# A change to a kernel

A Trainium2 kernel in Tile. Each change is traced through the code before it is run; then its result is given, and at the end why.

## The inputs

From the reference program:

~~~python
kernel_name = 'mk_seq_preln_d2_jaxref_r8_7569d6'
~~~

The reference program's inputs, by name, type and shape:

~~~text
L0_attn_x: float32 [4, 512, 256]
L0_attn_slope_rate: float32 [16, 1, 1]
L0_attn_W_qkvu: float32 [1024, 256]
L0_attn_W_out: float32 [256, 256]
L0_ffn_SU_ug: float32 [256]
L0_ffn_SU_dp: float32 [1024]
L0_ffn_Wscale_ug: float32 [2048]
L0_ffn_Wscale_dp: float32 [256]
L0_ffn_W_up: float32 [1024, 256]
L0_ffn_W_gate: float32 [1024, 256]
L0_ffn_W_down: float32 [256, 1024]
L1_attn_Wq: float32 [256, 256]
L1_attn_Wk: float32 [64, 256]
L1_attn_Wv: float32 [64, 256]
L1_attn_Wo: float32 [256, 256]
L1_ffn_ln_w: float32 [256]
L1_ffn_ff_ln_w: float32 [256]
L1_ffn_wq: float32 [256, 2048]
L1_ffn_wk: float32 [256, 512]
L1_ffn_wv: float32 [256, 512]
L1_ffn_wo: float32 [2048, 256]
L1_ffn_wg: float32 [256, 16]
L1_ffn_w1: float32 [16, 256, 256]
L1_ffn_w3: float32 [16, 256, 256]
L1_ffn_w2: float32 [16, 256, 256]
~~~

## The kernel

This version passes the check below. Parts that the changes do not touch are left out, as marked.

~~~python
from contextlib import ExitStack
import numpy as np
import concourse.bass as bass
import concourse.tile as tile
from concourse import mybir
from concourse._compat import with_exitstack
from concourse.masks import make_identity
F32 = mybir.dt.float32
AF = mybir.ActivationFunctionType
ALU = mybir.AluOpType
AX = mybir.AxisListType
P = 128
B = 4
S = 512
D = 256
NT = S // P
KC = D // P
EPS_LN = 1e-5
EPS_LIN = 1e-6
EPS_RMS = 1e-5
TOP_K = 4
NEXP = 16
C_COLS = {}
# ... lines 24 to 39 left out
C_N = _at
S_COLS = {}
# ... lines 42 to 51 left out
):
    S_COLS[_name] = slice(_at, _at + _n)
    _at += _n
S_N = _at
R_NAMES = ("q3", "kcos3", "ksin3", "qcos4", "qsin4", "kcos4", "ksin4")
@with_exitstack
def kernel_body(
    ctx: ExitStack,
    tc: tile.TileContext,
    x: bass.AP,
    consts: bass.AP,
    rope: bass.AP,
    small: bass.AP,
    w_qk: bass.AP,
    w_vu: bass.AP,
    w_lo: bass.AP,
    w_ug: bass.AP,
    w_dn: bass.AP,
    w_q3: bass.AP,
    w_kv3: bass.AP,
    w_o3: bass.AP,
    w_q4: bass.AP,
    w_k4: bass.AP,
    w_v4: bass.AP,
    w_o4: bass.AP,
    w_g: bass.AP,
    w_exp: bass.AP,
    out: bass.AP,
):
    nc = tc.nc
    xv = x.rearrange("b (t p) d -> (b t) p d", p=P)
    ov = out.rearrange("b (t p) d -> (b t) p d", p=P)
    cp = ctx.enter_context(tc.tile_pool(name="const", bufs=1))
    xp = ctx.enter_context(tc.tile_pool(name="resid", bufs=1))
    stat = ctx.enter_context(tc.tile_pool(name="stat", bufs=4))
    early = ExitStack()
    common = early.enter_context(tc.tile_pool(name="common", bufs=2, side="right"))
    pool_of = {}
    def open_psum(stack, name):
        pool_of["ps"] = stack.enter_context(
            tc.tile_pool(name=name, bufs=2, space=bass.MemoryType.PSUM)
        )
    open_psum(early, "ps")
    def psum2(name):
        return pool_of["ps"].tile([P, 2, 512], F32, tag="wide", bufs=2, name=name)
    def psum1(name):
        return pool_of["ps"].tile([P, 512], F32, tag="one", bufs=4, name=name)
    xt = [xp.tile([P, D], F32, tag=f"x{i}", name=f"x{i}") for i in range(B * NT)]
    cst = cp.tile([P, C_N], F32, tag="cst", name="cst")
    sml = cp.tile([P, S_N], F32, tag="sml", name="sml")
    for i in range(NT):
        nc.sync.dma_start(out=xt[i], in_=xv[i])
    nc.scalar.dma_start(out=cst, in_=consts)
    nc.scalar.dma_start(out=sml, in_=small)
    ident = cp.tile([P, P], F32, tag="ident", name="ident")
    make_identity(nc, ident)
    eps_ln = cp.tile([P, 1], F32, tag="eps_ln", name="eps_ln")
    nc.gpsimd.memset(eps_ln, EPS_LN)
    eps_lin = cp.tile([P, 1], F32, tag="eps_lin", name="eps_lin")
    nc.gpsimd.memset(eps_lin, EPS_LIN)
    eps_rms = cp.tile([P, 1], F32, tag="eps_rms", name="eps_rms")
    nc.gpsimd.memset(eps_rms, EPS_RMS)
    def C(name):
        return cst[:, C_COLS[name]]
    def SM(name):
        return sml[:, S_COLS[name]]
    w3 = ExitStack()
    wp3 = w3.enter_context(tc.tile_pool(name="w_a1", bufs=1, side="right"))
    wq3 = wp3.tile([P, KC, 512], F32, tag="wq3", name="wq3")
    wkv3 = wp3.tile([P, KC, 320], F32, tag="wkv3", name="wkv3")
    wo3 = wp3.tile([P, 4, D], F32, tag="wo3", name="wo3")
    rtab3 = wp3.tile([P, 3, S], F32, tag="rtab3", name="rtab3")
    tops = [wp3.tile([P, P], F32, tag=f"top{i}", name=f"top{i}") for i in range(2 * NT)]
    for top in tops:
        nc.gpsimd.memset(top, 0.0)
    latest = {}
    def transposed_pair(dst, col, srcs, scale=None):
        pt = psum1("pt").rearrange("p (c n) -> p c n", c=KC)
        for i, src in enumerate(srcs):
            for c in range(KC):
                nc.tensor.transpose(
                    pt[:, c, i * P : (i + 1) * P], src[:, c * P : (c + 1) * P], ident
                )
        if scale is None:
            nc.vector.tensor_copy(dst[:, :, col : col + 2 * P], pt)
        else:
            for c in range(KC):
                nc.vector.tensor_scalar_mul(
                    dst[:, c, col : col + 2 * P], pt[:, c, :], scale[:, c : c + 1]
                )
    def inv_root(var, eps, n, scale=1.0):
        root = stat.tile([P, n], F32, tag="root", name="root")
        latest["root"] = nc.scalar.activation(
            root, var, AF.Sqrt, bias=eps, scale=scale
        )
        inv = stat.tile([P, n], F32, tag="inv", name="inv")
        nc.vector.reciprocal(inv, root)
        return inv
    def layernorm(b, pool, tag, bufs):
        mv = stat.tile([P, NT, 2], F32, tag="mv", name="mv")
        for t in range(NT):
            st = stat.tile([P, 6], F32, tag="bn", name="bn")
            nc.vector.bn_stats(st, xt[b * NT + t])
            nc.vector.bn_aggr(mv[:, t, :], st)
        inv = inv_root(mv[:, :, 1], eps_ln, NT)
        tiles = []
        for t in range(NT):
            xn = pool.tile([P, D], F32, tag=tag, bufs=bufs, name=tag)
            nc.vector.tensor_scalar(
                xn, xt[b * NT + t], mv[:, t, 0:1], inv[:, t : t + 1],
                ALU.subtract, ALU.mult,
            )
            tiles.append(xn)
        return tiles
    def layernorm_T(b):
        tiles = layernorm(b, common, "xn", 6)
        xnT = common.tile([P, KC, S], F32, tag="xnT", name="xnT")
        for t in range(0, NT, 2):
            transposed_pair(xnT, t * P, tiles[t : t + 2])
        return xnT
    def project(dst, w, cols, srcT, tok):
        n = w.shape[1]
        for c in range(n):
            nc.tensor.matmul(
                dst, lhsT=w[:, c, cols], rhs=srcT[:, c, tok],
                start=(c == 0), stop=(c == n - 1),
            )
    def project_tok(dst, srcT, tok, w, cols, chunks=None):
        chunks = list(range(w.shape[1])) if chunks is None else chunks
        for i, c in enumerate(chunks):
            nc.tensor.matmul(
                dst, lhsT=srcT[:, i, tok], rhs=w[:, c, cols],
                start=(i == 0), stop=(i == len(chunks) - 1),
            )
    def tok(t):
        return slice(t * P, (t + 1) * P)
    with ExitStack() as l0:
        wp = l0.enter_context(tc.tile_pool(name="w_l0", bufs=1))
        wqk = wp.tile([P, KC, 512], F32, tag="wqk", name="wqk")
        wvu = wp.tile([P, KC, 512], F32, tag="wvu", name="wvu")
        wlo = wp.tile([P, KC, D], F32, tag="wlo", name="wlo")
        wug = [
            wp.tile([P, KC, 512], F32, tag=f"wug{n}", name=f"wug{n}") for n in range(4)
        ]
        wdn = wp.tile([P, 8, D], F32, tag="wdn", name="wdn")
        wtmp = wp.tile([P, 8, D], F32, tag="wtmp", name="wtmp")
# ... lines 198 to 209 left out
        with ExitStack() as a0:
            ap0 = a0.enter_context(tc.tile_pool(name="a0", bufs=2))
            tb = a0.enter_context(tc.tile_pool(name="a0_tab", bufs=1))
            nst = tb.tile([P, 16], F32, tag="nst", name="nst")
            nc.vector.tensor_scalar_mul(nst, SM("slope_tok"), -1.0)
            nsf = tb.tile([P, 2], F32, tag="nsf", name="nsf")
            nc.vector.tensor_scalar_mul(nsf, SM("slope_feat"), -1.0)
            decay = tb.tile([P, 4, 2, 2, P], F32, tag="decay", name="decay")
# ... lines 218 to 229 left out
            qdec = tb.tile([P, 2, P], F32, tag="qdec", name="qdec")
# ... lines 231 to 234 left out
            kdec = tb.tile([P, 16], F32, tag="kdec", name="kdec")
            nc.scalar.activation(kdec, nst, AF.Exp, scale=C("karr"))
            bdec = tb.tile([P, 2], F32, tag="bdec", name="bdec")
            nc.scalar.activation(bdec, nsf, AF.Exp, scale=float(P))
            for b in range(B):
                xnT = layernorm_T(b)
                qs = ap0.tile([P, 2, S], F32, tag="qs", name="qs")
                ks = ap0.tile([P, 2, S], F32, tag="ks", name="ks")
# ... lines 243 to 250 left out
                q2 = ap0.tile([P, 2, 2, S], F32, tag="q2", name="q2")
# ... lines 252 to 255 left out
                qd = ap0.tile([P, 2, S], F32, tag="qd", name="qd")
# ... lines 257 to 263 left out
                ouT = ap0.tile([P, KC, S], F32, tag="ouT", name="ouT")
                ssq = stat.tile([P, NT], F32, tag="ssq", name="ssq")
                state = None
                ous = []
                for t in range(NT):
                    pv = psum1("pv")
                    project_tok(pv, xnT, tok(t), wvu, slice(0, 512))
                    vu = ap0.tile([P, 512], F32, tag="vu", name="vu", bufs=3)
                    nc.scalar.copy(vu, pv)
                    sm = []
                    for half in range(2):
# ... lines 275 to 284 left out
                        s = ap0.tile([P, 2, 2, 2, P], F32, tag="sm", name="sm", bufs=4)
# ... lines 286 to 312 left out
                    if t < NT - 1:
# ... lines 314 to 318 left out
                        kd = ap0.tile([P, D], F32, tag="kd", name="kd")
# ... lines 320 to 333 left out
                        new = ap0.tile([P, 2, P], F32, tag="state", name="state", bufs=3)
# ... lines 335 to 345 left out
                    junk = common.tile([P, D], F32, tag="junk", name="junk")
# ... lines 347 to 349 left out
                    ou = ap0.tile([P, D], F32, tag="ou", name="ou", bufs=4)
# ... lines 351 to 362 left out
        with ExitStack() as f0:
            fp = f0.enter_context(tc.tile_pool(name="f0", bufs=2))
            su_ug = wp.tile([P, 2], F32, tag="su_ug", name="su_ug")
            nc.vector.tensor_scalar_mul(su_ug, SM("su_ug"), 1.0 / 16.0)
            su_dp = wp.tile([P, 8], F32, tag="su_dp", name="su_dp")
# ... lines 368 to 381 left out
            for h in (1, 2, 4):
# ... lines 383 to 386 left out
                for i, op in ((0, ALU.add), (1, ALU.subtract)):
                    for n in range(4 // h):
                        nc.gpsimd.tensor_tensor(
                            dv[:, n, i], sv[:, n, 0], sv[:, n, 1], op
                        )
                src, dst = dst, src
            wde = wp.tile([P, 8, D], F32, tag="wde", name="wde")
            for a in range(0, 8, 2):
                ph = psum1("phd").rearrange("p (i d) -> p i d", i=2)
                nc.tensor.matmul(
                    ph, lhsT=C("hpos"), rhs=src[:, a : a + 2, :], start=True, stop=True
                )
                for i in range(2):
# ... lines 400 to 404 left out
            for b in range(B):
                xnT = layernorm_T(b)
                hT = fp.tile([P, 8, S], F32, tag="hT", name="hT")
                for m in range(8):
                    pgu = psum2("pgu")
                    for i, col in ((0, 1024 + m * P), (1, m * P)):
                        project(
                            pgu[:, i, :], wug[col // 512],
                            slice(col % 512, col % 512 + P), xnT, slice(0, S),
                        )
                    g = fp.tile([P, S], F32, tag="g", name="g", bufs=3)
                    nc.scalar.activation(
                        g, pgu[:, 0, :], AF.Silu, scale=ws[:, 8 + m : 9 + m]
                    )
                    nc.vector.scalar_tensor_tensor(
# ... lines 420 to 422 left out
                for t in range(NT):
                    py = psum1("py")
                    project_tok(py[:, :D], hT, tok(t), wde, slice(0, D))
                    xi = xt[b * NT + t]
                    nc.vector.tensor_tensor(xi, py[:, :D], xi, ALU.add)
    wp1 = ctx.enter_context(tc.tile_pool(name="w_l1", bufs=1))
    rtab = wp1.tile([P, 4, S], F32, tag="rtab", name="rtab")
    nc.sync.dma_start(out=rtab, in_=rope[:, 3:, :])
    def R(name):
        i = R_NAMES.index(name)
        return rtab3[:, i, :] if i < 3 else rtab[:, i - 3, :]
    wq4 = wp1.tile([P, KC, 2048], F32, tag="wq4", name="wq4")
    wk4 = wp1.tile([P, KC, 512], F32, tag="wk4", name="wk4")
    wv4 = wp1.tile([P, KC, 512], F32, tag="wv4", name="wv4")
    wo4 = wp1.tile([P, 16, D], F32, tag="wo4", name="wo4")
    wg = wp1.tile([P, KC, NEXP], F32, tag="wg", name="wg")
    nc.sync.dma_start(out=wk4, in_=w_k4)
    nc.sync.dma_start(out=wv4, in_=w_v4)
    for c in range(KC):
        nc.sync.dma_start(out=wq4[:, c, :], in_=w_q4[:, c, :])
    nc.sync.dma_start(out=wo4, in_=w_o4)
    nc.sync.dma_start(out=wg, in_=w_g)
    h2 = wp1.tile([P, KC, B * S], F32, tag="h2", name="h2")
    mvs = wp1.tile([P, B * NT, 2], F32, tag="mvs", name="mvs")
    zinv = wp1.tile([P, B * NT], F32, tag="zinv", name="zinv")
    hinv = wp1.tile([P, B * NT], F32, tag="hinv", name="hinv")
    wt = wp1.tile([P, B * NT, NEXP], F32, tag="wt", name="wt")
    parity = [0]
    def next_tops():
        parity[0] ^= 1
        return tops[NT * parity[0] : NT * parity[0] + NT]
    def maxima_T(top, pool):
        pm = psum1("pm")
        for t in range(NT):
            nc.tensor.transpose(pm[:, tok(t)], top[t], ident)
        mT = pool.tile([P, S], F32, tag="mT", name="mT")
        nc.vector.tensor_copy(mT, pm)
        return mT
    def rows(g):
        return slice(32 * g, 32 * g + 32)
    with ExitStack() as a1:
        ap1 = a1.enter_context(tc.tile_pool(name="a1", bufs=2))
        v1s = []
        for i in range(2):
            v1 = ap1.tile([P, NT, 4, 32], F32, tag=f"v1_{i}", bufs=1, name=f"v1_{i}")
            nc.gpsimd.memset(v1, 1.0)
            v1s.append(v1)
        halves = [i + 16 if i < 16 else i for i in range(32)]
        for b in range(B):
            xnT = layernorm_T(b)
            qr = ap1.tile([P, 4, S], F32, tag="qr", name="qr")
            for j in range(4):
                pq = psum1("pq")
                project(pq, wq3, slice(j * P, (j + 1) * P), xnT, slice(0, S))
                nc.vector.tensor_tensor(qr[:, j, :], pq, R("q3"), ALU.mult)
            parts = []
            for i, name in ((0, "kcos3"), (1, "ksin3")):
                pk = psum1("pk3")
                project(pk, wkv3, slice(i * P, (i + 1) * P), xnT, slice(0, S))
                part = ap1.tile([P, S], F32, tag=f"kpart{i}", bufs=1, name=f"kpart{i}")
                nc.vector.tensor_tensor(part, pk, R(name), ALU.mult)
                parts.append(part)
            kr = ap1.tile([P, S], F32, tag="kr", name="kr")
            nc.gpsimd.tensor_tensor(kr, parts[0], parts[1], ALU.add)
            pv = psum1("pv3").rearrange("p (t n) -> p t n", t=NT)
            for t in range(NT):
                project_tok(pv[:, t, :64], xnT, tok(t), wkv3, slice(256, 320))
            v1 = v1s[b % 2]
            for g in range(4):
                nc.vector.tensor_copy(v1[:, :, g, :16], pv[:, :, g * 16 : (g + 1) * 16])
            top = next_tops()
            for t in range(NT):
                for j in range(4):
                    for half in range(2):
                        sc = psum2("sc")
                        for i in range(2):
                            g = 2 * half + i
                            nc.tensor.matmul(
                                sc[:, i, :], lhsT=qr[rows(g), j, tok(t)],
                                rhs=kr[rows(g), :], start=True, stop=True,
                            )
                        nc.vector.tensor_reduce(
                            top[t].rearrange("p (g n) -> p g n", n=32)[
                                :, 2 * half : 2 * half + 2, j
                            ],
                            sc, AX.X, ALU.max,
                        )
            mT = maxima_T(top, ap1)
            aoT = ap1.tile([P, 4, S], F32, tag="aoT", bufs=1, name="aoT")
            for j in range(4):
                oT = psum1("oT")
                for c in range(NT):
                    pTs = []
                    for half in range(2):
                        sT = psum2("sT")
                        for i in range(2):
                            g = 2 * half + i
                            nc.tensor.matmul(
                                sT[:, i, :], lhsT=kr[rows(g), tok(c)],
                                rhs=qr[rows(g), j, :], start=True, stop=False,
                            )
                        for i in range(2):
                            g = 2 * half + i
                            nc.tensor.matmul(
                                sT[:, i, :], lhsT=C("sel")[rows(g), j * P : (j + 1) * P],
                                rhs=mT[rows(g), :], start=False, stop=True,
                            )
                        pT = ap1.tile([P, 2, S], F32, tag="pT", name="pT", bufs=4)
                        nc.scalar.activation(pT, sT, AF.Exp)
                        pTs.append(pT)
                    for g in range(4):
                        nc.tensor.matmul(
                            oT[rows(g), :], lhsT=v1[:, c, g, :],
                            rhs=pTs[g // 2][:, g % 2, :],
                            start=(c == 0), stop=(c == NT - 1),
                        )
                sums = ap1.tile([P, S], F32, tag="sums", bufs=1, name="sums")
                nc.vector.stream_shuffle(sums, oT, halves)
                nc.vector.reciprocal(sums, sums)
                nc.vector.tensor_tensor(aoT[:, j, :], oT, sums, ALU.mult)
            for t in range(NT):
                py = psum1("py")
                project_tok(py[:, :D], aoT, tok(t), wo3, slice(0, D))
                xi = xt[b * NT + t]
                nc.vector.tensor_tensor(xi, py[:, :D], xi, ALU.add)
                st = stat.tile([P, 6], F32, tag="bn", name="bn")
                nc.vector.bn_stats(st, xi)
                nc.vector.bn_aggr(mvs[:, b * NT + t, :], st)
    inv = inv_root(mvs[:, :, 1], eps_ln, B * NT)
    nc.vector.tensor_copy(zinv, inv)
    msq = stat.tile([P, B * NT], F32, tag="msq", name="msq")
    nc.vector.tensor_tensor(msq, zinv, zinv, ALU.mult)
    nc.vector.tensor_tensor(msq, msq, mvs[:, :, 1], ALU.mult)
    inv = inv_root(msq, eps_rms, B * NT)
    nc.vector.tensor_tensor(hinv, inv, zinv, ALU.mult)
    w3.close()
    early.close()
    with ExitStack() as a2:
        a2.enter_context(tc.manual_schedule())
        with tc.issue_after(latest["root"].ins):
            nc.scalar.preload_act_table_set("natural_log_exp_and_others")
        ap2 = a2.enter_context(tc.tile_pool(name="a2", bufs=2))
        psu = a2.enter_context(
            tc.tile_pool(name="ps_a2", bufs=6, space=bass.MemoryType.PSUM)
        )
        def unit(name):
            return psu.tile([P, 512], F32, tag="u", bufs=6, name=name)
        NQ = 2 * B
        NS = 4 * NQ
        hTs, zs, krs, vss, qrs, lots, mTs, oTs, pvs, pend = ({} for _ in range(10))
        def norm_rows(b):
            hTs[b] = ap2.tile([P, KC, S], F32, tag="hT", bufs=2, name="hT")
            hn = []
            for t in range(NT):
                i = b * NT + t
                h = ap2.tile([P, D], F32, tag="hn", bufs=4, name="hn")
                nc.gpsimd.tensor_scalar(
                    h, xt[i], mvs[:, i, 0:1], hinv[:, i : i + 1],
                    ALU.subtract, ALU.mult,
                )
                hn.append(h)
            return hn
        def normed(b):
            zs[b] = ap2.tile([P, NT, D], F32, tag="z", bufs=2, name="z")
            for t in range(NT):
                i = b * NT + t
                nc.gpsimd.tensor_scalar(
                    zs[b][:, t, :], xt[i], mvs[:, i, 0:1], zinv[:, i : i + 1],
                    ALU.subtract, ALU.mult,
                )
        def turn(dst, col, srcs, scale):
            pt = unit("pt").rearrange("p (c n) -> p c n", c=KC)
            for i, src in enumerate(srcs):
                for c in range(KC):
                    nc.tensor.transpose(
                        pt[:, c, i * P : (i + 1) * P], src[:, c * P : (c + 1) * P], ident
                    )
            for c in range(KC):
                nc.vector.tensor_scalar_mul(
                    dst[:, c, col : col + 2 * P], pt[:, c, :], scale[:, c : c + 1]
                )
        def rope_part(w, base, i, hT, cos, sin):
            pr = unit("pr")
            project(pr, w, slice((base + i) * P, (base + i + 1) * P), hT, slice(0, S))
            parts = []
            for name in (cos, sin):
                part = ap2.tile([P, S], F32, tag=f"rope{i}{name[1:]}", bufs=1, name="rope")
                nc.vector.tensor_tensor(part, pr, R(name), ALU.mult)
                parts.append(part)
            return parts
        def rope_join(dst, lo, hi):
            nc.gpsimd.tensor_tensor(dst[:, 0, :], lo[0], hi[1], ALU.subtract)
            nc.gpsimd.tensor_tensor(dst[:, 1, :], hi[0], lo[1], ALU.add)
        def q_lo(s):
            q, j = divmod(s, 4)
            pend[s] = rope_part(
                wq4, 8 * (q % 2) + 2 * j, 0, hTs[q // 2], "qcos4", "qsin4"
            )
        def q_hi(s):
            q, j = divmod(s, 4)
            hi = rope_part(
                wq4, 8 * (q % 2) + 2 * j, 1, hTs[q // 2], "qcos4", "qsin4"
            )
            qr = ap2.tile([P, 2, S], F32, tag="qr4", bufs=6, name="qr4")
            rope_join(qr, pend.pop(s), hi)
            qrs[s] = qr
        def keys_lo(q):
            pend["k"] = rope_part(wk4, 2 * (q % 2), 0, hTs[q // 2], "kcos4", "ksin4")
        def keys_hi(q):
            hi = rope_part(wk4, 2 * (q % 2), 1, hTs[q // 2], "kcos4", "ksin4")
            kr = ap2.tile([P, 2, S], F32, tag="kr4", bufs=3, name="kr4")
            rope_join(kr, pend.pop("k"), hi)
            krs[q] = kr
        def values(q, half):
            if half == 0:
                vss[q] = ap2.tile([P, NT, 256], F32, tag="vs4", bufs=2, name="vs4")
            pv = unit("pv4").rearrange("p (t n) -> p t n", t=2)
            for i in range(2):
                project_tok(
                    pv[:, i, :], hTs[q // 2], tok(2 * half + i), wv4,
                    slice(256 * (q % 2), 256 * (q % 2) + 256),
                )
            nc.scalar.copy(vss[q][:, 2 * half : 2 * half + 2, :], pv)
        def out_proj(s, half):
            q, j = divmod(s, 4)
            py = unit("py4").rearrange("p (t n) -> p t n", t=2)
            for i in range(2):
                project_tok(
                    py[:, i, :], oTs[s], tok(2 * half + i), wo4, slice(0, D),
                    chunks=[8 * (q % 2) + 2 * j, 8 * (q % 2) + 2 * j + 1],
                )
            z = zs[q // 2][:, 2 * half : 2 * half + 2, :]
            nc.vector.tensor_tensor(z, py, z, ALU.add)
        def row_fill(s, ts):
            q, j = divmod(s, 4)
            if j == 0 and ts == (3,):
                for name in ("mx", "nm", "sm"):
                    lots[q, name] = ap2.tile(
# ... lines 661 to 678 left out
            for g in range(4):
                masked = ap2.tile([P, S], F32, tag="masked", bufs=4, name="masked")
# ... lines 681 to 692 left out
            return out
        def row_sums(s, parts):
            q, j = divmod(s, 4)
            for t, g, masked in parts:
                nc.scalar.activation(
                    masked, masked, AF.Exp, bias=lots[q, "nm"][:, t, g, j : j + 1],
                    accum_out=lots[q, "sm"][:, t, g, j : j + 1],
                )
        def row_logs(q):
            ls = stat.tile([P, NT, 4, 4], F32, tag="ls", bufs=2, name="ls")
            nc.scalar.activation(ls, lots[q, "sm"], AF.Ln)
            top = tops4[q % 2]
            nc.gpsimd.tensor_tensor(
                top.rearrange("p t (g n) -> p t g n", n=32)[:, :, :, :4],
                lots[q, "mx"], ls, ALU.add,
            )
        def logs_T(q):
            pm = unit("pm4")
            for t in range(NT):
                nc.tensor.transpose(pm[:, tok(t)], tops4[q % 2][:, t, :], ident)
            mT = ap2.tile([P, S], F32, tag="mT", bufs=1, name="mT")
            nc.vector.tensor_copy(mT, pm)
            mTs[q] = mT
# ... lines 716 to 737 left out
        def col_exp(fill):
            cs, us = fill
            pT = ap2.tile([P, 4, S], F32, tag="pT4", bufs=2, name="pT4")
# ... lines 741 to 743 left out
            for c in cs:
# ... lines 745 to 748 left out
                at += S - c * P
            return cs, pT
        def weigh(s, probs):
            q = s // 4
            cs, pT = probs
            if cs == (0,):
                pvs[s] = [
                    psu.tile([P, 512], F32, tag=f"po{k}", bufs=1, name="po4")
                    for k in range(2)
                ]
            for k in range(2):
                at = 0
                for c in cs:
                    n = S - c * P
                    for g in range(4):
                        nc.tensor.matmul(
                            pvs[s][k][rows(g), c * P :],
                            lhsT=vss[q][:, c, g * 64 + 32 * k : g * 64 + 32 * k + 32],
                            rhs=pT[:, g, at : at + n],
                            start=(c == 0), stop=(cs == (2,)),
                        )
                    at += n
        def weighed(s):
            oT = ap2.tile([P, 2, S], F32, tag="oT4", bufs=1, name="oT4")
            for k in range(2):
                nc.vector.tensor_copy(oT[:, k, :], pvs[s][k])
            del pvs[s]
            oTs[s] = oT
        def route(b):
            z = zs[b]
            st = {}
            def squares():
                ssq = stat.tile([P, NT], F32, tag="ssq", name="ssq")
                for t in range(NT):
                    junk = ap2.tile([P, D], F32, tag="hn", bufs=4, name="junk")
                    nc.scalar.activation(
                        junk, z[:, t, :], AF.Square, accum_out=ssq[:, t : t + 1]
                    )
                v = stat.tile([P, NT], F32, tag="rt_v", name="rt_v")
                nc.vector.tensor_scalar(
                    v, ssq, 1.0 / D, EPS_RMS, ALU.mult, ALU.add
                )
                y = stat.tile([P, NT], F32, tag="rt_y", name="rt_y")
                nc.scalar.activation(y, v, AF.Ln)
                nc.scalar.activation(y, y, AF.Exp, scale=-0.5)
                r = stat.tile([P, NT], F32, tag="rt_r", name="rt_r")
                nc.vector.tensor_tensor(r, y, y, ALU.mult)
                nc.vector.tensor_tensor(r, r, v, ALU.mult)
                nc.vector.tensor_scalar(r, r, -0.5, 1.5, ALU.mult, ALU.add)
                nc.vector.tensor_tensor(r, r, y, ALU.mult)
                st["inv"] = r
            def scale():
                st["hn"] = []
                for t in range(NT):
                    h = ap2.tile([P, D], F32, tag="hn", bufs=4, name="hn")
                    nc.gpsimd.tensor_scalar(
                        h, z[:, t, :], st["inv"][:, t : t + 1], None, ALU.mult
                    )
                    st["hn"].append(h)
            def turn_half(half):
                turn(
                    h2, b * S + 2 * half * P, st["hn"][2 * half : 2 * half + 2],
                    SM("ff_ln_w"),
                )
            def logits():
                pl = unit("pl").rearrange("p (t n) -> p t n", t=NT)
                for t in range(NT):
                    project_tok(
                        pl[:, t, :NEXP], h2, slice(b * S + t * P, b * S + (t + 1) * P),
                        wg, slice(0, NEXP),
                    )
                st["lg"] = ap2.tile([P, NT, NEXP], F32, tag="lg", bufs=1, name="lg")
                nc.vector.tensor_copy(st["lg"], pl[:, :, :NEXP])
                st["rank"] = ap2.tile([P, NT, NEXP], F32, tag="rank", bufs=1, name="rank")
            def residual():
                for t in range(NT):
                    xi = xt[b * NT + t]
                    nc.gpsimd.tensor_tensor(xi, xi, z[:, t, :], ALU.add)
            def ranks(half):
                ts = slice(2 * half, 2 * half + 2)
                shape = [P, 2, NEXP, NEXP]
                lg = st["lg"][:, ts, :]
                mine = lg.unsqueeze(3).to_broadcast(shape)
                other = lg.unsqueeze(2).to_broadcast(shape)
                above = ap2.tile(shape, F32, tag="above", bufs=1, name="above")
                nc.vector.tensor_tensor(above, other, mine, ALU.is_gt)
                same = ap2.tile(shape, F32, tag="same", bufs=1, name="same")
# ... lines 836 to 841 left out
                st["above"] = above
            def count(half):
                nc.vector.tensor_reduce(
                    st["rank"][:, 2 * half : 2 * half + 2, :], st["above"], AX.X, ALU.add
                )
            def gates():
                lg = st["lg"]
                sel = ap2.tile([P, NT, NEXP], F32, tag="selx", bufs=1, name="selx")
                nc.vector.tensor_scalar(sel, st["rank"], float(TOP_K), None, ALU.is_lt)
                mx = stat.tile([P, NT], F32, tag="mx", name="mx")
                nc.vector.tensor_reduce(mx, lg, AX.X, ALU.max)
                ex = ap2.tile([P, NT, NEXP], F32, tag="ex", bufs=1, name="ex")
# ... lines 854 to 858 left out
                den = stat.tile([P, NT], F32, tag="den", name="den")
                nc.vector.tensor_reduce(den, ex, AX.X, ALU.add)
                rden = stat.tile([P, NT], F32, tag="rden", name="rden")
# ... lines 862 to 872 left out
        for i in range(2):
            top = ap2.tile([P, NT, P], F32, tag=f"top4_{i}", bufs=1, name="top4")
# ... lines 875 to 877 left out
        def extra():
            if soon or later:
                (soon or later).pop(0)()
        def fresh(b):
            hn = []
            return [
                lambda: hn.extend(norm_rows(b)),
                lambda: turn(hTs[b], 0, hn[:2], SM("ln_w")),
                lambda: turn(hTs[b], 2 * P, hn[2:], SM("ln_w")),
            ]
        for piece in fresh(0):
# ... lines 889 to 891 left out
        last = None
# ... lines 893 to 951 left out
        for piece in route(B - 1):
            piece()
    with ExitStack() as m1:
        open_psum(m1, "ps_m1")
        ep = m1.enter_context(tc.tile_pool(name="m1", bufs=2))
        wep = m1.enter_context(tc.tile_pool(name="w_exp", bufs=2))
        for e in range(NEXP):
            we = wep.tile([P, 6, D], F32, tag="we", name="we")
            nc.sync.dma_start(out=we, in_=w_exp[e])
            for b in range(B):
# ... lines 962 to 965 left out
                g = ep.tile([P, 2, S], F32, tag="eg", name="eg")
# ... lines 967 to 970 left out
                aT = ep.tile([P, 2, S], F32, tag="aT", name="aT")
# ... lines 972 to 1025 left out
def _chunks(w):
    k, n = w.shape
    return np.ascontiguousarray(w.reshape(k // P, P, n).transpose(1, 0, 2))
def _cols(v):
    return np.asarray(v).reshape(-1, P).T
def _arrays(i):
# ... lines 1032 to 1051 left out
    half = np.where(row < 16, row, (row - 16 + 8) % 16)
    q3 = np.concatenate([(4 * grp + j) * 16 + half for j in range(4)])
# ... lines 1054 to 1076 left out
    wo3 = np.where(np.tile(row < 16, 4)[:, None], a["L1_attn_Wo"].T[o3], np.float32(0))
# ... lines 1078 to 1105 left out
def kernel(**inputs):
# ... lines 1107 to 1110 left out
    for name, a in _arrays(inputs).items():
        a = np.ascontiguousarray(a)
        arrays[f"in_{name}_dram"] = a
        args.append(
            nc.dram_tensor(
# ... lines 1116 to 1118 left out
    args.append(nc.dram_tensor("out_0_dram", (B, S, D), F32, kind="ExternalOutput").ap())
# ... lines 1120 to 1124 left out
~~~

## The check

Each version is built for the chip and then run in the instruction-level simulator with its race detector on. The run must end, and the outputs must be finite and agree with the reference within bounds. A version can fail by a data race, a semaphore race, a deadlock, NaN or inf, wrong values, a read of memory that it has not written, or a refusal by the build. The simulator fills memory that was never written with NaN and refuses most reads of bytes that still belong to an earlier tile. Tile gives a tile its slot at its first write; tiles of one tag take their slots in the order in which the code first writes them, while other ready work may be reordered; a deadlock over slots is found when the kernel is built. The race detector takes semaphore waits and drains, with what follows from them, as order. Queue order serves between TensorE's matmuls and transposes, except in the row-tile case below; on another engine it does not order a compute instruction's write after an earlier compute instruction's read, whatever the distance. It also counts as data races, when nothing orders them, two engines on one PSUM bank and 32-partition quadrant, reads included; two matmuls from different row tiles of one tiling mode into one bank and quadrant; and two Pool instructions in which different Q7 cores both read or both write the same 16 partitions, the cores being counted from each operand's start partition. A wait on an engine's compute instruction covers its earlier compute instructions. Most reads of SBUF or PSUM bytes last written under another tensor's name are refused, padding included.

## Change 1, to the kernel above

~~~diff
--- before.py
+++ after.py
@@ -85,13 +85,14 @@
     xp = ctx.enter_context(tc.tile_pool(name="resid", bufs=1))
     stat = ctx.enter_context(tc.tile_pool(name="stat", bufs=4))
     early = ExitStack()
-    common = early.enter_context(tc.tile_pool(name="common", bufs=2, side="right"))
+    common = early.enter_context(tc.tile_pool(name="common", bufs=2))
     pool_of = {}
     def open_psum(stack, name):
         pool_of["ps"] = stack.enter_context(
             tc.tile_pool(name=name, bufs=2, space=bass.MemoryType.PSUM)
         )
-    open_psum(early, "ps")
+    banks = ExitStack()
+    open_psum(banks, "ps")
     def psum2(name):
         return pool_of["ps"].tile([P, 2, 512], F32, tag="wide", bufs=2, name=name)
     def psum1(name):
@@ -121,6 +122,8 @@
     wkv3 = wp3.tile([P, KC, 320], F32, tag="wkv3", name="wkv3")
     wo3 = wp3.tile([P, 4, D], F32, tag="wo3", name="wo3")
     rtab3 = wp3.tile([P, 3, S], F32, tag="rtab3", name="rtab3")
+    amv = wp3.tile([P, B * NT, 2], F32, tag="amv", name="amv")
+    ainv = wp3.tile([P, B * NT], F32, tag="ainv", name="ainv")
     tops = [wp3.tile([P, P], F32, tag=f"top{i}", name=f"top{i}") for i in range(2 * NT)]
     for top in tops:
         nc.gpsimd.memset(top, 0.0)
@@ -147,6 +150,18 @@
         inv = stat.tile([P, n], F32, tag="inv", name="inv")
         nc.vector.reciprocal(inv, root)
         return inv
+    def inv_root_log(var, eps, n, scale=1.0):
+        v = stat.tile([P, n], F32, tag="rt_v", name="rt_v")
+        nc.vector.tensor_scalar(v, var, scale, eps, ALU.mult, ALU.add)
+        y = stat.tile([P, n], F32, tag="rt_y", name="rt_y")
+        nc.scalar.activation(y, v, AF.Ln)
+        nc.scalar.activation(y, y, AF.Exp, scale=-0.5)
+        r = stat.tile([P, n], F32, tag="rt_r", name="rt_r")
+        nc.vector.tensor_tensor(r, y, y, ALU.mult)
+        nc.vector.tensor_tensor(r, r, v, ALU.mult)
+        nc.vector.tensor_scalar(r, r, -0.5, 1.5, ALU.mult, ALU.add)
+        nc.vector.tensor_tensor(r, r, y, ALU.mult)
+        return r
     def layernorm(b, pool, tag, bufs):
         mv = stat.tile([P, NT, 2], F32, tag="mv", name="mv")
         for t in range(NT):
@@ -425,6 +440,12 @@
                     project_tok(py[:, :D], hT, tok(t), wde, slice(0, D))
                     xi = xt[b * NT + t]
                     nc.vector.tensor_tensor(xi, py[:, :D], xi, ALU.add)
+                    st = stat.tile([P, 6], F32, tag="bn", name="bn")
+                    nc.vector.bn_stats(st, xi)
+                    nc.vector.bn_aggr(amv[:, b * NT + t, :], st)
+                inv = inv_root(amv[:, b * NT : (b + 1) * NT, 1], eps_ln, NT)
+                nc.vector.tensor_copy(ainv[:, b * NT : (b + 1) * NT], inv)
+    early.close()
     wp1 = ctx.enter_context(tc.tile_pool(name="w_l1", bufs=1))
     rtab = wp1.tile([P, 4, S], F32, tag="rtab", name="rtab")
     nc.sync.dma_start(out=rtab, in_=rope[:, 3:, :])
@@ -447,120 +468,191 @@
     zinv = wp1.tile([P, B * NT], F32, tag="zinv", name="zinv")
     hinv = wp1.tile([P, B * NT], F32, tag="hinv", name="hinv")
     wt = wp1.tile([P, B * NT, NEXP], F32, tag="wt", name="wt")
-    parity = [0]
-    def next_tops():
-        parity[0] ^= 1
-        return tops[NT * parity[0] : NT * parity[0] + NT]
-    def maxima_T(top, pool):
-        pm = psum1("pm")
-        for t in range(NT):
-            nc.tensor.transpose(pm[:, tok(t)], top[t], ident)
-        mT = pool.tile([P, S], F32, tag="mT", name="mT")
-        nc.vector.tensor_copy(mT, pm)
-        return mT
     def rows(g):
         return slice(32 * g, 32 * g + 32)
+    banks.close()
     with ExitStack() as a1:
+        a1.enter_context(tc.manual_schedule())
+        with tc.issue_after(latest["root"].ins):
+            nc.scalar.preload_act_table_set("natural_log_exp_and_others")
         ap1 = a1.enter_context(tc.tile_pool(name="a1", bufs=2))
+        psa = a1.enter_context(
+            tc.tile_pool(name="ps_a1", bufs=7, space=bass.MemoryType.PSUM)
+        )
+        def unit1(name):
+            return psa.tile([P, 512], F32, tag="u", bufs=7, name=name)
         v1s = []
         for i in range(2):
             v1 = ap1.tile([P, NT, 4, 32], F32, tag=f"v1_{i}", bufs=1, name=f"v1_{i}")
             nc.gpsimd.memset(v1, 1.0)
             v1s.append(v1)
-        halves = [i + 16 if i < 16 else i for i in range(32)]
-        for b in range(B):
-            xnT = layernorm_T(b)
-            qr = ap1.tile([P, 4, S], F32, tag="qr", name="qr")
-            for j in range(4):
-                pq = psum1("pq")
-                project(pq, wq3, slice(j * P, (j + 1) * P), xnT, slice(0, S))
-                nc.vector.tensor_tensor(qr[:, j, :], pq, R("q3"), ALU.mult)
-            parts = []
-            for i, name in ((0, "kcos3"), (1, "ksin3")):
-                pk = psum1("pk3")
-                project(pk, wkv3, slice(i * P, (i + 1) * P), xnT, slice(0, S))
-                part = ap1.tile([P, S], F32, tag=f"kpart{i}", bufs=1, name=f"kpart{i}")
-                nc.vector.tensor_tensor(part, pk, R(name), ALU.mult)
-                parts.append(part)
-            kr = ap1.tile([P, S], F32, tag="kr", name="kr")
-            nc.gpsimd.tensor_tensor(kr, parts[0], parts[1], ALU.add)
-            pv = psum1("pv3").rearrange("p (t n) -> p t n", t=NT)
+        to_sums = [i + 16 if i < 16 else i for i in range(32)]
+        xnTs, qr1, kr1, mT1, ao1, pv1 = ({} for _ in range(6))
+        def rows_of(b):
+            tiles = []
             for t in range(NT):
-                project_tok(pv[:, t, :64], xnT, tok(t), wkv3, slice(256, 320))
-            v1 = v1s[b % 2]
+                i = b * NT + t
+                xn = ap1.tile([P, D], F32, tag="xn1", bufs=4, name="xn1")
+                nc.gpsimd.tensor_scalar(
+                    xn, xt[i], amv[:, i, 0:1], ainv[:, i : i + 1],
+                    ALU.subtract, ALU.mult,
+                )
+                tiles.append(xn)
+            xnTs[b] = ap1.tile([P, KC, S], F32, tag="xnT1", name="xnT1")
+            return tiles
+        def turn1(b, half, srcs):
+            pt = unit1("pt1").rearrange("p (c n) -> p c n", c=KC)
+            for i, src in enumerate(srcs):
+                for c in range(KC):
+                    nc.tensor.transpose(
+                        pt[:, c, i * P : (i + 1) * P], src[:, c * P : (c + 1) * P], ident
+                    )
+            nc.scalar.copy(xnTs[b][:, :, 2 * half * P : 2 * (half + 1) * P], pt)
+        def queries1(b, j):
+            pq = unit1("pq")
+            project(pq, wq3, slice(j * P, (j + 1) * P), xnTs[b], slice(0, S))
+            qr1[b, j] = ap1.tile([P, S], F32, tag="qr", bufs=6, name="qr")
+            nc.vector.tensor_tensor(qr1[b, j], pq, R("q3"), ALU.mult)
+        kparts = {}
+        def keys1(b, i):
+            pk = unit1("pk3")
+            project(pk, wkv3, slice(i * P, (i + 1) * P), xnTs[b], slice(0, S))
+            part = ap1.tile([P, S], F32, tag=f"kpart{i}", bufs=1, name=f"kpart{i}")
+            nc.vector.tensor_tensor(part, pk, R(("kcos3", "ksin3")[i]), ALU.mult)
+            kparts[i] = part
+            if i == 1:
+                kr1[b] = ap1.tile([P, S], F32, tag="kr", bufs=3, name="kr")
+                nc.gpsimd.tensor_tensor(kr1[b], kparts[0], kparts[1], ALU.add)
+        def values1(b):
+            pv = unit1("pv3").rearrange("p (t n) -> p t n", t=NT)
+            for t in range(NT):
+                project_tok(pv[:, t, :64], xnTs[b], tok(t), wkv3, slice(256, 320))
+            nc.scalar.copy(
+                v1s[b % 2][:, :, :, :16],
+                pv[:, :, :64].rearrange("p t (g d) -> p t g d", g=4),
+            )
+        def row_fill1(b, j, t):
+            top = tops[NT * (b % 2) + t]
             for g in range(4):
-                nc.vector.tensor_copy(v1[:, :, g, :16], pv[:, :, g * 16 : (g + 1) * 16])
-            top = next_tops()
+                sc = unit1("sc")
+                nc.tensor.matmul(
+                    sc, lhsT=qr1[b, j][rows(g), tok(t)], rhs=kr1[b][rows(g), :],
+                    start=True, stop=True,
+                )
+                nc.vector.tensor_reduce(
+                    top[:, 32 * g + j : 32 * g + j + 1], sc, AX.X, ALU.max
+                )
+        def maxima1(b):
+            pm = unit1("pm")
             for t in range(NT):
-                for j in range(4):
-                    for half in range(2):
-                        sc = psum2("sc")
-                        for i in range(2):
-                            g = 2 * half + i
-                            nc.tensor.matmul(
-                                sc[:, i, :], lhsT=qr[rows(g), j, tok(t)],
-                                rhs=kr[rows(g), :], start=True, stop=True,
-                            )
-                        nc.vector.tensor_reduce(
-                            top[t].rearrange("p (g n) -> p g n", n=32)[
-                                :, 2 * half : 2 * half + 2, j
-                            ],
-                            sc, AX.X, ALU.max,
-                        )
-            mT = maxima_T(top, ap1)
-            aoT = ap1.tile([P, 4, S], F32, tag="aoT", bufs=1, name="aoT")
-            for j in range(4):
-                oT = psum1("oT")
-                for c in range(NT):
-                    pTs = []
-                    for half in range(2):
-                        sT = psum2("sT")
-                        for i in range(2):
-                            g = 2 * half + i
-                            nc.tensor.matmul(
-                                sT[:, i, :], lhsT=kr[rows(g), tok(c)],
-                                rhs=qr[rows(g), j, :], start=True, stop=False,
-                            )
-                        for i in range(2):
-                            g = 2 * half + i
-                            nc.tensor.matmul(
-                                sT[:, i, :], lhsT=C("sel")[rows(g), j * P : (j + 1) * P],
-                                rhs=mT[rows(g), :], start=False, stop=True,
-                            )
-                        pT = ap1.tile([P, 2, S], F32, tag="pT", name="pT", bufs=4)
-                        nc.scalar.activation(pT, sT, AF.Exp)
-                        pTs.append(pT)
-                    for g in range(4):
-                        nc.tensor.matmul(
-                            oT[rows(g), :], lhsT=v1[:, c, g, :],
-                            rhs=pTs[g // 2][:, g % 2, :],
-                            start=(c == 0), stop=(c == NT - 1),
-                        )
-                sums = ap1.tile([P, S], F32, tag="sums", bufs=1, name="sums")
-                nc.vector.stream_shuffle(sums, oT, halves)
-                nc.vector.reciprocal(sums, sums)
-                nc.vector.tensor_tensor(aoT[:, j, :], oT, sums, ALU.mult)
-            for t in range(NT):
-                py = psum1("py")
-                project_tok(py[:, :D], aoT, tok(t), wo3, slice(0, D))
-                xi = xt[b * NT + t]
-                nc.vector.tensor_tensor(xi, py[:, :D], xi, ALU.add)
-                st = stat.tile([P, 6], F32, tag="bn", name="bn")
-                nc.vector.bn_stats(st, xi)
-                nc.vector.bn_aggr(mvs[:, b * NT + t, :], st)
-    inv = inv_root(mvs[:, :, 1], eps_ln, B * NT)
-    nc.vector.tensor_copy(zinv, inv)
-    msq = stat.tile([P, B * NT], F32, tag="msq", name="msq")
-    nc.vector.tensor_tensor(msq, zinv, zinv, ALU.mult)
-    nc.vector.tensor_tensor(msq, msq, mvs[:, :, 1], ALU.mult)
-    inv = inv_root(msq, eps_rms, B * NT)
-    nc.vector.tensor_tensor(hinv, inv, zinv, ALU.mult)
+                nc.tensor.transpose(pm[:, tok(t)], tops[NT * (b % 2) + t], ident)
+            mT1[b] = ap1.tile([P, S], F32, tag="mT", name="mT")
+            nc.vector.tensor_copy(mT1[b], pm)
+        def col_fill1(b, j, c):
+            us = [unit1("sT") for _ in range(4)]
+            for g in range(4):
+                nc.tensor.matmul(
+                    us[g], lhsT=kr1[b][rows(g), tok(c)], rhs=qr1[b, j][rows(g), :],
+                    start=True, stop=False,
+                )
+            for g in range(4):
+                nc.tensor.matmul(
+                    us[g], lhsT=C("sel")[rows(g), j * P : (j + 1) * P],
+                    rhs=mT1[b][rows(g), :], start=False, stop=True,
+                )
+            pT = ap1.tile([P, 4, S], F32, tag="pT", bufs=3, name="pT")
+            for g in range(4):
+                nc.scalar.activation(pT[:, g, :], us[g], AF.Exp)
+            return pT
+        def weigh1(b, j, c, pT):
+            if c == 0:
+                pv1[b, j] = psa.tile([P, 512], F32, tag="oT", bufs=1, name="oT")
+            for g in range(4):
+                nc.tensor.matmul(
+                    pv1[b, j][rows(g), :], lhsT=v1s[b % 2][:, c, g, :],
+                    rhs=pT[:, g, :], start=(c == 0), stop=(c == NT - 1),
+                )
+        def sums1(b, j):
+            if j == 0:
+                ao1[b] = ap1.tile([P, 4, S], F32, tag="aoT", name="aoT")
+            raw = ap1.tile([P, S], F32, tag="raw", name="raw")
+            nc.scalar.copy(raw, pv1.pop((b, j)))
+            sums = ap1.tile([P, S], F32, tag="sums", bufs=1, name="sums")
+            nc.vector.stream_shuffle(sums, raw, to_sums)
+            return raw, sums
+        def normalise1(b, j, raw, sums):
+            r = ap1.tile([P, S], F32, tag="r1", bufs=1, name="r1")
+            nc.scalar.activation(r, sums, AF.Ln)
+            nc.scalar.activation(r, r, AF.Exp, scale=-1.0)
+            nc.gpsimd.tensor_tensor(sums, sums, r, ALU.mult)
+            nc.gpsimd.tensor_scalar(sums, sums, -1.0, 2.0, ALU.mult, ALU.add)
+            nc.gpsimd.tensor_tensor(raw, raw, r, ALU.mult)
+            nc.gpsimd.tensor_tensor(ao1[b][:, j, :], raw, sums, ALU.mult)
+        def out_proj1(b, t):
+            py = unit1("py3")
+            project_tok(py[:, :D], ao1[b], tok(t), wo3, slice(0, D))
+            xi = xt[b * NT + t]
+            nc.vector.tensor_tensor(xi, py[:, :D], xi, ALU.add)
+            st = stat.tile([P, 6], F32, tag="bn", name="bn")
+            nc.vector.bn_stats(st, xi)
+            nc.vector.bn_aggr(mvs[:, b * NT + t, :], st)
+        def fresh1(b):
+            xn = []
+            return [
+                lambda: (xn.extend(rows_of(b)), turn1(b, 0, xn[:2])),
+                lambda: turn1(b, 1, xn[2:]),
+                lambda: keys1(b, 0),
+                lambda: keys1(b, 1),
+                lambda: queries1(b, 0),
+            ]
+        fill1 = []
+        def extra1():
+            if fill1:
+                fill1.pop(0)()
+        for piece in fresh1(0):
+            piece()
+        last = held = None
+        for s in range(-4, 4 * B + 1):
+            b, j = divmod(s, 4)
+            if j == 1 and b + 2 < B:
+                fill1.extend(fresh1(b + 2))
+            if j == 1 and b + 1 < B:
+                fill1.append(lambda b=b: values1(b + 1))
+            if j == 1 and 0 < b:
+                fill1.extend([lambda t=t, b=b: out_proj1(b - 1, t) for t in range(NT)])
+            for i in range(NT):
+                if b + 1 < B:
+                    row_fill1(b + 1, j, i)
+                if i == 0 and b + 1 < B and j < 3:
+                    queries1(b + 1, j + 1)
+                elif i == 0 and j == 0 and 0 <= b < B:
+                    maxima1(b)
+                else:
+                    extra1()
+                if i == 0 and j == 0 and 0 <= b < B and b + 1 < B:
+                    maxima1(b)
+                if held is not None and i == 1:
+                    normalise1(*held)
+                    held = None
+                pT = col_fill1(b, j, i) if 0 <= b < B else None
+                if last is not None:
+                    weigh1(*last)
+                    if last[2] == NT - 1:
+                        held = last[:2] + sums1(*last[:2])
+                last = (b, j, i, pT) if pT is not None else None
+        assert held is None
+        for t in range(NT):
+            out_proj1(B - 1, t)
+        inv = inv_root_log(mvs[:, :, 1], EPS_LN, B * NT)
+        nc.vector.tensor_copy(zinv, inv)
+        msq = stat.tile([P, B * NT], F32, tag="msq", name="msq")
+        nc.vector.tensor_tensor(msq, zinv, zinv, ALU.mult)
+        nc.vector.tensor_tensor(msq, msq, mvs[:, :, 1], ALU.mult)
+        inv = inv_root_log(msq, EPS_RMS, B * NT)
+        nc.vector.tensor_tensor(hinv, inv, zinv, ALU.mult)
     w3.close()
-    early.close()
     with ExitStack() as a2:
         a2.enter_context(tc.manual_schedule())
-        with tc.issue_after(latest["root"].ins):
-            nc.scalar.preload_act_table_set("natural_log_exp_and_others")
         ap2 = a2.enter_context(tc.tile_pool(name="a2", bufs=2))
         psu = a2.enter_context(
             tc.tile_pool(name="ps_a2", bufs=6, space=bass.MemoryType.PSUM)
@@ -784,19 +876,7 @@
                     nc.scalar.activation(
                         junk, z[:, t, :], AF.Square, accum_out=ssq[:, t : t + 1]
                     )
-                v = stat.tile([P, NT], F32, tag="rt_v", name="rt_v")
-                nc.vector.tensor_scalar(
-                    v, ssq, 1.0 / D, EPS_RMS, ALU.mult, ALU.add
-                )
-                y = stat.tile([P, NT], F32, tag="rt_y", name="rt_y")
-                nc.scalar.activation(y, v, AF.Ln)
-                nc.scalar.activation(y, y, AF.Exp, scale=-0.5)
-                r = stat.tile([P, NT], F32, tag="rt_r", name="rt_r")
-                nc.vector.tensor_tensor(r, y, y, ALU.mult)
-                nc.vector.tensor_tensor(r, r, v, ALU.mult)
-                nc.vector.tensor_scalar(r, r, -0.5, 1.5, ALU.mult, ALU.add)
-                nc.vector.tensor_tensor(r, r, y, ALU.mult)
-                st["inv"] = r
+                st["inv"] = inv_root_log(ssq, EPS_RMS, NT, scale=1.0 / D)
             def scale():
                 st["hn"] = []
                 for t in range(NT):
~~~

### Trace

1. The hunks in order.
   - `common` moves from the right side to the left. PSUM pool "ps" moves to its own stack `banks`.
   - `amv` and `ainv` are added to `wp3`. `inv_root_log` is added with tags rt_v, rt_y and rt_r.
   - The end of the f0 loop adds bn_stats into `amv` and a copy into `ainv`. `early.close()` and `banks.close()` are placed before a1.
   - a1 is rewritten under `tc.manual_schedule()`. PSUM tag "u" has bufs=7 and "oT" has bufs=1. SBUF tags are xn1 4, xnT1 2, qr 6, kpart0/1 1, kr 3, mT 2, pT 3, aoT 2, raw 2, sums 1, r1 1.
   - The final norms use `inv_root_log`. The table preload moves from a2 to a1. `route` calls `inv_root_log`.

2. Pool stacking. On the left, `common` opens after const, resid and stat. w_l0 opens above it and closes with `l0`, then `early.close()` runs, then w_l1 opens. On the right only `w_a1` remains, closed by `w3.close()` after a1 exits. `layernorm_T` has no call after `early.close()`, so no tile is asked from a closed pool. The order is nested.

3. PSUM banks in a1. A [P,512] F32 tile is 2048 bytes, one bank, so 7 + 1 = 8 banks after `banks.close()`. That fits exactly.

4. SBUF in a1.
   - ap1 holds v1 4, xn1 4, xnT1 8, qr 12, kparts 4, kr 6, mT 4, pT 24, aoT 16, raw 4, sums 2 and r1 2, which is 90 KiB.
   - w_l1 is about 65.4 KiB, resid 16 and w_a1 about 20.7.
   - That makes about 192 KiB before const and stat. The widths in C_COLS and S_COLS are left out, so no total can be formed.

5. New names. `amv[:, b*NT+t, :]` is written by bn_aggr for all 16 rows, and `ainv` is copied for each b. `rows_of` reads both later, so each read has a writer. `inv_root_log` receives floats for scale and eps, legal immediates. The Pool instructions in `normalise1` take only SBUF operands (`raw` is a ScalarE copy), so the ban on Pool touching PSUM holds.

6. Could row tiles collide in PSUM? `row_fill1` gives each g its own `unit1("sc")`. `col_fill1` gives each g its own us[g], and both matmuls into it use rows(g). A bank passes to another row tile only after its VectorE or ScalarE reader releases it. `weigh1` contracts over 128 partitions and differs only in column tile. No two row tiles share a live bank.

7. Single-slot oT. `weigh1(b,j,3)` and `sums1` run at i=0 of the next s. `weigh1(b,j+1,0)` allocates at i=1, after `nc.scalar.copy(raw, ...)`. The `sums` tile is written at i=0 and consumed at i=1 by `normalise1`. At s=16 (b=4, j=0), held is set at i=0 and cleared at i=1, so the assert holds.

8. Does the qr tag, bufs=6, ever need a seventh slot? The loop is run by hand.
   - Before the loop: qr(0,0) is allocation 1.
   - s=-4 (b=-1, j=0): i=0 allocates (0,1), number 2. fill1 is empty.
   - s=-3 (j=1): fill1 gains five pieces of fresh1(1), then values1(0). i=0 allocates (0,2), number 3. i=1..3 run three pieces.
   - s=-2: i=0 allocates (0,3), number 4. i=1 runs keys1(1,1). i=2 allocates (1,0), number 5. i=3 runs values1(0).
   - s=-1: no allocation, since j=3 and fill1 is empty.
   - s=0 (b=0, j=0): i=0 allocates (1,1), number 6. The col_fills read (0,0) through i=3.
   - s=1: fill1 gains fresh1(2) and values1(1). i=0 allocates (1,2), number 7, in the slot of (0,0), whose last reader was `col_fill1(0,0,3)` in s=0. This is fine. i=1..3 run both turns and keys1(2,0).
   - s=2: i=0 allocates (1,3), number 8, in the slot of (0,1), last read at s=1, i=3. This is fine. i=1 runs keys1(2,1). i=2 runs queries1(2,0), number 9.

9. What is free at s=2, i=2? The live tiles are (0,2), (0,3), (1,0), (1,1), (1,2) and (1,3), six in all. (0,2) is still read by `col_fill1(0,2,2)` later in this same trip and by `col_fill1(0,2,3)` at i=3. (0,3) is read throughout s=3. The b=1 tiles are all read by col_fills from s=4 on. So the write `nc.vector.tensor_tensor(qr1[2, 0], pq, R("q3"), ALU.mult)` needs a slot whose release depends on instructions later in the written order.

10. Could other engines run ahead and free (0,2)?
    - The block is under `manual_schedule`, so each engine keeps the written order.
    - VectorE stands at the qr write, and its pq unit stays held.
    - TensorE could pass `col_fill1(0,2,2)`, whose four units ScalarE frees. At i=3, `row_fill1(1,2,3)` then takes four sc units, whose reductions queue on VectorE behind the blocked write.
    - pq plus four sc units is five of seven. values1(1) takes one and ScalarE frees it.
    - `col_fill1(0,2,3)` then wants four with only two free, so the last reader of (0,2) cannot issue. The cycle closes even on this generous reading. If slots are given in full program order, it closes at once.

11. Other tags, for an earlier stop.
    - kr has 3 slots. kr(2) is the third allocation. kr(3) comes in b=1, after kr(0) finished at s=3.
    - xnT1(2) reuses xnT1(0), last read by values1(0) and queries1(0,3), both at s=-2.
    - pT has 3 slots and at most two live.
    - The xn1 tiles are turned before the next `rows_of`.
    - mT(1) is written in s=4.
    None of these blocks before s=2.

12. Values. `normalise1` makes r·raw·(2 − sums·r), a Newton step for 1/sums. `to_sums` equals the old `halves`. `v1s` keeps its ones outside columns :16. `maxima1` is written after all four row_fills of its b. `_arrays` is left out, but its layout is untouched.

13. Weighing. The qr pool runs one slot short at s=2, i=2. This follows from loop counts alone and does not depend on timing. It would be met when the build assigns slots, before any simulated race or value. The unformed SBUF total is the only competitor. The forecast is a deadlock over the tag "qr".

Verdict before the run: it deadlocks (chance of passing: 4 in 100).

### Result

The version deadlocked.

~~~text
DeadlockException: Deadlock detected!
Tile qr_2846 (needed by I-2847, InstTensorTensor from kernel.py::515) is waiting for a slot of tag 'qr' (without tag= or offset=, a tile's tag is its name) of pool 'a1' (bufs=6); all of that tag's slots are held by qr_2237, qr_2316, qr_2352, qr_2439, qr_2580, qr_2756.
Tile sT_2893 (needed by I-2897, InstMatmult from kernel.py::554) is waiting for a slot of tag 'u' of pool 'ps_a1' (bufs=7); all of that tag's slots are held by pq_2843, sT_2891, sT_2892, sc_2869, sc_2872, sc_2875, sc_2878.
If the tiles on a line above must be live at the same time, raise bufs= for their tag or give some of them another tag.
  line 1200, in kernel: with tile.TileContext(nc) as tc:
~~~

## Trying a fix

Steps 9 and 10 found this fault: qr_2846 is `queries1(2, 0)`, a seventh live tile behind six holders. Of tag 'u', pq_2843, four sc and two sT fill all seven, so sT_2893 waits. A repair must issue that query at j = 3, where only five are live.

~~~diff
--- before.py
+++ after.py
@@ -604,5 +604,4 @@
                 lambda: keys1(b, 0),
                 lambda: keys1(b, 1),
-                lambda: queries1(b, 0),
             ]
         fill1 = []
@@ -612,4 +611,5 @@
         for piece in fresh1(0):
             piece()
+        queries1(0, 0)
         last = held = None
         for s in range(-4, 4 * B + 1):
@@ -626,4 +626,6 @@
                 if i == 0 and b + 1 < B and j < 3:
                     queries1(b + 1, j + 1)
+                elif i == 0 and j == 3 and b + 2 < B:
+                    queries1(b + 2, 0)
                 elif i == 0 and j == 0 and 0 <= b < B:
                     maxima1(b)
~~~

At j = 3 the live tiles are (b,3) and (b+1,0) to (b+1,3), so the new query makes six; `col_fill1(b,3,3)` then frees one before the next query. It still precedes `row_fill1(b+2,0,0)`. One `extra1` turn goes, but for b = 1 nine pieces meet nine turns before that block ends. No space is added. The left-out SBUF widths and faults hidden after the deadlock remain the risk. Chance of passing: 83 in 100.

The patched version passed the check.

The patch cures the fault: the run passed, though not on a chip. It confirms the reordering only as a whole. Where `b + 2 < B`, the first query of batch b + 2 comes later than in change 1, still before batch b ends, and the j = 3, i = 0 turn of batch b goes to no other filler. "A repair must issue that query at j = 3" is too strong: by the same count, raising `bufs=6` on `qr` to seven would also remove the shortage, at 2 KiB more per partition.

## Why change 1 failed

The rule comes from the check's text: a tile gets its slot at its first write, and tiles of one tag are first written in written order. A first write that finds no free slot waits for the last reader of one. If that reader is written later, it must be able to run while the write waits; steps 9 and 10 show that here it could not. The code before the change did not depend on that: each batch took one four-query `qr` tile, by default from two slots, and all readers of the tile two batches earlier were written above that request.

On a chip. The build stops while the instructions are being ordered, so no program exists and nothing reaches a chip.

The trace in hindsight. The verdict was right. Steps 8 and 9 decided it, and step 10 foresaw the second half. Step 10 rested on an assumption, that `manual_schedule` keeps each engine's written order; the message agrees with it. The patched version settles that the SBUF total left open in step 4 fits, since it adds no tile. Step 12 left the hidden `_arrays` aside; the pass supports its values in the simulator. Step 12 also miscounts: `row_fill1` is called sixteen times for each b, not four; all sixteen do precede `maxima1`, so its conclusion stands.

To carry over. When a hand-ordered pipeline fetches tiles for a later batch, list at each request the tiles of that tag whose last reader is written later, and compare that count plus one with `bufs`. An excess is a deadlock only if those later readers cannot run while the write waits, so count also the PSUM slots held behind the stalled instruction.
